# A change to a kernel

A Trainium2 kernel in raw Bass. Each change is traced through the code before it is run; then its result is given, and at the end why.

## The inputs

From the reference program:

~~~python
kernel_name = 'mk_vit_tower_d1_tok_img256_94b556'
~~~

The reference program's inputs, by name, type and shape:

~~~text
x: float32 [8, 3, 512, 512]
L0_tok_Wp: float32 [768, 256]
L0_tok_bp: float32 [256]
L0_tok_W1: float32 [2, 256]
L0_tok_b1: float32 [256]
L0_tok_W2: float32 [256, 256]
L0_tok_b2: float32 [256]
L0_attn_ln_gamma: float32 [256]
L0_attn_ln_beta: float32 [256]
L0_attn_W_qkv: float32 [768, 256]
L0_attn_W_gate: float32 [256, 256]
L0_attn_b_gate: float32 [256]
L0_attn_W_final: float32 [256, 256]
L0_attn_b_final: float32 [256]
L0_ffn_W1: float32 [256, 1024]
L0_ffn_b1: float32 [1024]
L0_ffn_Wg: float32 [1024, 8]
L0_ffn_bg: float32 [8]
L0_ffn_Wd: float32 [8, 1024, 256]
L0_ffn_bd: float32 [8, 256]
~~~

## The kernel

This version passes the check below. Parts that the changes do not touch are left out, as marked.

~~~python
from contextlib import ExitStack
import concourse.bass as bass
from concourse import mybir
F32 = mybir.dt.float32
F32R = mybir.dt.float32r
I32 = mybir.dt.int32
ALU = mybir.AluOpType
ACT = mybir.ActivationFunctionType
AX_X = mybir.AxisListType.X
P = 128
IMAGES = 8
TOKENS = 1024
TILES = TOKENS // P
ALL_TILES = IMAGES * TILES
D = 256
DC = D // P
KC = 3 * 16 * 16 // P
HALF = TOKENS // 2
HEADS, HD = 8, 32
GROUPS = HEADS // 4
STEPS = HEADS * TILES
HID = 1024
HC = HID // P
EXPERTS = 8
SLOTS = ALL_TILES + EXPERTS
# ... lines 26 to 30 left out
G_STEPS = STEPS // GROUPS
PR = 8
SR = 2
O_BANK, SPARE = 4, 6
EPS = 1e-5
SCALE = float(HD) ** -0.5
def vit_layer_kernel(nc, x, w_patch, pos_in, pos_w1, pos_w2, pos_bias, ln_gamma, ln_beta, w_qk, w_v,
# ... lines 38 to 42 left out
    with ExitStack() as ctx:
        def sem(name):
            return ctx.enter_context(nc.semaphore(name))
        def tensor(stack, name, shape, dt=F32):
            return stack.enter_context(nc.sbuf_tensor(name, shape, dt))
        ps = ctx.enter_context(nc.psum_tensor("ps", [P, 8, 512], F32))
        ident = tensor(ctx, "ident", [P, P])
        wf1 = tensor(ctx, "wf1", [P, 2, DC, HID], F32R)
        bf1 = tensor(ctx, "bf1", [P, HC])
        ones = tensor(ctx, "ones", [P, P], F32R)
        logits = tensor(ctx, "logits", [P, ALL_TILES, EXPERTS])
        up = tensor(ctx, "up", [P, P])
        rnk = tensor(ctx, "rnk", [P, EXPERTS])
        brt = tensor(ctx, "brt", [P, EXPERTS])
        sst = tensor(ctx, "sst", [P, SLOTS])
        tid = tensor(ctx, "tid", [P, ALL_TILES])
        col = tensor(ctx, "col", [P, P])
        sa = ExitStack()
        wp = tensor(sa, "wp", [P, KC, D])
        wqk = tensor(sa, "wqk", [P, DC, 2 * D])
        wv = tensor(sa, "wv", [P, DC, D])
        wg = tensor(sa, "wg", [P, DC, D])
        wfin = tensor(sa, "wfin", [P, DC, D])
        wr = tensor(sa, "wr", [P, HC, 32])
        posb = tensor(sa, "posb", [P, TILES, D])
        vecs = tensor(sa, "vecs", [P, 3, DC])
        gamma, beta, bgate = vecs[:, 0, :], vecs[:, 1, :], vecs[:, 2, :]
        hbgate = tensor(sa, "hbgate", [P, DC])
        bfin = tensor(sa, "bfin", [P, D])
        pick = tensor(sa, "pick", [P, EXPERTS])
        xt = tensor(sa, "xt", [P, 2, KC, P])
        hres = tensor(sa, "hres", [P, 2, TILES, D])
        a = tensor(sa, "a", [P, TILES, D])
# ... lines 76 to 90 stand in the diff
        gate = tensor(sa, "gate", [P, DC, TOKENS])
        staged = tensor(sa, "staged", [P, STAGED, HALF])
        turned = ExitStack()
        nt = tensor(turned, "nt", [P, DC, TOKENS])
        pr = tensor(turned, "pr", [P, PR, TOKENS])
        turned.close()
        rear = ExitStack()
        nt_high = tensor(rear, "nt_high", [P, DC, TOKENS], F32R)
        nt_low = tensor(rear, "nt_low", [P, DC, TOKENS], F32R)
        lt = tensor(rear, "lt", [P, 4, HALF])[:, 0, :]
        ht = tensor(rear, "ht", [P, HC, HALF])
        rear.close()
        posin = pr[0:3, 0, :]
        posw1 = pr[0:3, 1, 0:D]
        sa.close()
# ... lines 106 to 110 left out
        wd = tensor(sc, "wd", [P, 2, EXPERTS, HC, D], F32R)
        bd = tensor(sc, "bd", [P, EXPERTS, D], F32R)
        sb = ExitStack()
        wd_raw = tensor(sb, "wd_raw", [P, WD_BUFFERS, HC // 2, D])
# ... lines 115 to 129 left out
        place_f = tensor(sb, "place_f", [P, ALL_TILES])
        low_i = tensor(sb, "low_i", [P, ALL_TILES], I32)
        bd_raw = tensor(sb, "bd_raw", [EXPERTS, D])
        bd_parts = tensor(sb, "bd_parts", [EXPERTS, 2, D], F32R)
        sb.close()
        hg = tensor(sc, "hg", [P, 2, 2, HC, P], F32R)
# ... lines 136 to 145 stand in the diff
                     "row_in4 row_in5 gt_mm hg_high hg_low y_mm y_ready y_out0 y_out1 slots_in").split():
# ... lines 147 to 153 stand in the diff
        wd_in = [S[f"wd_in{i}"] for i in range(WD_BUFFERS)]
        def wd_piece(part, m):
# ... lines 156 to 164 stand in the diff
        def hold(eng, name, value):
            if not isinstance(value, int):
                value = eng.to_reg(value)
# ... lines 168 to 178 stand in the diff
                body(j)
        QK1_AT = {m: divmod(m, 2) for m in range(8)}
        EMBED_AT = {8 + m: divmod(m, 3) for m in range(24)}
        GATE_AT = {G_STEPS + 3 + m: divmod(m, 2) for m in range(4)}
        TURN_AT = {G_STEPS + 7 + j: j for j in range(8)}
        QK0_AT = {G_STEPS + 17 + 3 * j + c: (j, c) for j in range(4) for c in range(2)}
        LOW1_AT = {k + 2: j for k, (j, c) in QK1_AT.items() if c == 1}
        LOW0_AT = {k + 2: j for k, (j, c) in QK0_AT.items() if c == 1}
        NORM_AT = {2 + t: t for t in range(TILES)}
        SCALE_AT = {4 * i + 4: i for i in range(15) if i != 7}
        WEIGH_AT = {k: [(i, j) for i in range(15) if i != 7 for j in range(4)
                        if k == min(4 * i + 5 + j // 2 * 2, (i // TILES + 1) * G_STEPS - 1)] for k in range(STEPS)}
        assert max(EMBED_AT) < G_STEPS and max(LOW0_AT) < STEPS
# ... lines 192 to 205 stand in the diff
            def load_rest(b):
                for t in range(2, TILES):
                    hold(sp, "emb_mm", b * TILES + t - 1)
                    load_tile(b, t)
            def store_hidden(b, u):
                hf, kg, t = u // 8, u // 4 % 2, u % 4
                hold(sp, "hu_read", b * 16 + u + 1)
                sp.dma_start(rows_view[b, :, 4 * hf + t, kg * HALF:(kg + 1) * HALF], staged[:, u % STAGED, :]
                             ).then_inc(row_out[u % STAGED], 16)
            def load_stack(b, g, rear):
# ... lines 216 to 233 stand in the diff
                    for t in range(2):
                        hold(sp, "emb_mm", b * TILES + 7 + t)
                        load_tile(b + 1, t)
                    load_rest(b + 1)
                load_stack(b, 1, before)
                if before:
                    for u in range(4, 16):
                        store_hidden(b - 1, u)
            over_images(sp, image)
            for u in range(16):
                store_hidden(IMAGES - 1, u)
            sp.wait_ge(S["lg_done"], 2 * IMAGES)
            sp.wait_ge(S["h_out"], 16 * IMAGES)
            for i in range(STAGED):
                sp.wait_ge(row_out[i], 16 * IMAGES * 16 // STAGED)
            sp.dma_start(bd_raw[:], b_down).then_inc(S["bd_raw_in"], 16)
            def load_down(j):
                for i in range(WD_BUFFERS):
                    hold(sp, "wd_low", j * WD_BUFFERS + i + 1 - WD_BUFFERS)
                    sp.dma_start(wd_raw[:, i], w_down[j * WD_BUFFERS + i]).then_inc(wd_in[i], 16)
            over_pairs(sp, WD_PIECES // WD_BUFFERS, load_down)
            sp.wait_ge(S["bd_low"], 1)
            sp.wait_ge(S["bd_zero"], 1)
            for part in range(2):
                for e in range(EXPERTS):
                    sp.dma_start(bd[part:part + 1, e, :].bitcast(F32), bd_parts[e:e + 1, part, :].bitcast(F32)
                                 ).then_inc(S["bd_in"], 16)
            for i in range(2):
                sp.wait_ge(y_out[i], 16 * (SLOTS // 2))
        @block.gpsimd
# ... lines 264 to 281 stand in the diff
                                        ).then_inc(S["ha_ready"], 1)
# ... lines 283 to 298 stand in the diff
            nc.gpsimd.tensor_tensor(bd_parts[:, 1], bd_raw[:], bd_parts[:, 0].bitcast(F32), ALU.subtract
                                    ).then_inc(S["bd_low"], 1)
            def split_down(j):
                for i in range(WD_BUFFERS):
                    m = j * WD_BUFFERS + i
                    hold(pool, "wd_high", m + 1)
                    nc.gpsimd.tensor_tensor(wd_piece(1, m), wd_raw[:, i], wd_piece(0, m).bitcast(F32), ALU.subtract
# ... lines 306 to 308 left out
            pool.wait_ge(S["h_out"], 16 * IMAGES)
            pool.wait_ge(S["bd_in"], 16 * 2 * EXPERTS)
            for i in range(STAGED):
                pool.wait_ge(row_out[i], 16 * IMAGES * 16 // STAGED)
# ... lines 313 to 326 left out
                scatter_rows(s)
                if 1 <= s <= SLOTS - RING:
                    gather_rows(s + RING - 1)
        @block.tensor
        def _(pe):
# ... lines 332 to 353 stand in the diff
                    last = mm(spare(t)[:, 0:D], xt[:, t % 2, k, :], wp[:, k, :], start=(k == 0), stop=(k == KC - 1))
                if part == 2:
# ... lines 356 to 362 stand in the diff
                for t in range(4):
                    last = nc.tensor.transpose(spare(j)[:, t * P:(t + 1) * P],
                                               src[:, 4 * hf + t, c * P:(c + 1) * P], ident[:])
                last.then_inc(S["tr_mm"], 1)
            def project(b, g, j, c):
                hf, w = j // 2, j % 2
                if j >= 2 and c == 0:
                    wait(pe, "qk_lo", b * 8 + 4 * g + j - 1)
                last = mm(spare(j), wqk[:, c, w * D + g * P:w * D + (g + 1) * P],
                          nt[:, c, hf * HALF:(hf + 1) * HALF], start=(c == 0), stop=(c == DC - 1))
                if c == DC - 1:
# ... lines 374 to 381 stand in the diff
                    last = mm(ps[:, 2 * (k % SR) + j, :], stq[:, hh, i * P:(i + 1) * P],
                              stk[:, hh, j * 512:(j + 1) * 512], start=True, stop=True)
                last.then_inc(S["score_mm"], 1)
            def weigh(b, gi, j):
                i = gi % TILES
                if j == 0:
                    wait(pe, "vs_ready", b * 16 + gi + 1)
                    if i == 0:
                        wait(pe, "og_ready", b * 4 + 2 * (gi // TILES))
                for hh in range(4):
                    last = mm(ps[32 * hh:32 * hh + 32, O_BANK + j // 2, (j % 2) * D:(j % 2 + 1) * D], vs[:, gi % 2, hh, :],
                              pr[:, (4 * gi + hh) % PR, j * D:(j + 1) * D],
                              start=(i == 0 and j % 2 == 0), stop=(i == TILES - 1), skip_group_check=True)
                if j == 3:
                    last.then_inc(S["pv_mm"], 1)
            def values(b, pair):
                if pair == 0:
                    wait(pe, "qk_lo", b * 8 + 4)
                for j in (2 * pair, 2 * pair + 1):
                    if j >= 2:
                        wait(pe, "v_read", b * 4 + j - 1)
                    for t in range(2):
                        for c in range(DC):
                            last = mm(spare(j)[:, t * D:(t + 1) * D], nt[:, c, (2 * j + t) * P:(2 * j + t + 1) * P],
                                      wv[:, c, :], start=(c == 0), stop=(c == DC - 1), skip_group_check=True)
                    last.then_inc(S["v_mm"], 1)
            def gates(b, c2, hf, c):
                last = mm(spare(hf), wg[:, c, c2 * P:(c2 + 1) * P],
                          at[:, c, hf * HALF:(hf + 1) * HALF], start=(c == 0), stop=(c == DC - 1))
                if c == DC - 1:
                    last.then_inc(S["g_mm"], 1)
            def final(b):
                wait(pe, "og_ready", b * 4 + 4)
                for j in range(4):
                    if j >= 2:
                        wait(pe, "fin_h", b * 4 + j - 1)
                    elif isinstance(b, int) and b == IMAGES - 1:
                        wait(pe, "g_tanh", b * 4 + 3 + j)
                    else:
                        wait(pe, "v_read", b * 4 + 7 + j)
                    for t in range(2):
                        for c in range(DC):
                            last = mm(spare(j)[:, t * D:(t + 1) * D], gate[:, c, (2 * j + t) * P:(2 * j + t + 1) * P],
                                      wfin[:, c, :], start=(c == 0), stop=(c == DC - 1), skip_group_check=True)
                    last.then_inc(S["fin_mm"], 1)
            def norm_turn(b, exps):
                wait(pe, "xn_ready", b + 1)
                for j in range(4):
                    hf, c = j // 2, j % 2
                    if j % 2 == 0:
                        wait(pe, "exp_done", exps - 1 + j // 2)
                    for t in range(4):
                        last = nc.tensor.transpose(ps[:, j, t * P:(t + 1) * P],
                                                   n[:, 4 * hf + t, c * P:(c + 1) * P], ident[:])
                    last.then_inc(S["xt_mm"], 1)
            def hidden(b, hf, k, bank):
                half = slice(hf * HALF, (hf + 1) * HALF)
                for c in range(DC):
# ... lines 440 to 442 left out
                    last = mm(spare(bank), w_low, nt_high[:, c, half], start=False, stop=(c == DC - 1))
                last.then_inc(S["ff_mm"], 1)
            def partial_logits(b, hf, bank):
                wait(pe, "ff_act", b * 16 + 8 * hf + 8)
                for k in range(HC):
                    cg = 32 * (k % 4)
                    last = mm(spare(bank)[cg:cg + 32, :], wr[:, k, :], ht[:, k, :], start=(k < 4), stop=(k >= 4))
                last.then_inc(S["lg_mm"], 1)
            def turn_logits(b, hf, bank):
                wait(pe, "lt_ready", b * 2 + hf + 1)
                for t in range(4):
                    last = mm(spare(bank)[:, t * EXPERTS:(t + 1) * EXPERTS], lt[:, t * P:(t + 1) * P], pick[:],
                              start=True, stop=True)
                last.then_inc(S["lg2_mm"], 1)
            def turn_hidden(b, u):
# ... lines 458 to 461 left out
                for q in range(4):
                    last = nc.tensor.transpose(ps[:, u % 4, q * P:(q + 1) * P],
                                               ht[:, 4 * kg + q, t * P:(t + 1) * P], ident[:])
                last.then_inc(S["hu_mm"], 1)
            def router(b):
# ... lines 467 to 480 left out
                        wait(pe, "lg_done", b * 2 + 1)
                    else:
                        wait(pe, "ff_act", b * 16 + 8 + (k - 1 if k > 2 else 1))
                    hidden(b, 1, k, 1 if k == 1 else k)
                    turn_hidden(b, 4 + k)
# ... lines 486 to 503 stand in the diff
                    for j in range(4):
                        weigh(b - 1, 15, j)
                values(b, 1)
                if before:
                    final(b - 1)
                for j in range(2):
                    if before:
# ... lines 511 to 513 left out
                    for c in range(DC):
                        gates(b, 0, j, c)
                for k in range(STEPS):
                    if k == G_STEPS:
                        if after:
                            wait(pe, "emb_h", (b + 1) * TILES + TILES)
                        else:
                            wait(pe, "qk_lo", b * 8 + 8)
                        if before:
                            norm_turn(b - 1, b * STEPS + G_STEPS)
# ... lines 524 to 527 left out
                    if before and k in (G_STEPS, G_STEPS + 1):
                        wait(pe, "hu_read", b * 16 + 2 * (k - G_STEPS) - 2)
# ... lines 530 to 534 left out
                    if k in QK1_AT:
                        j, c = QK1_AT[k]
                        if j < 2 and c == 0:
                            wait(pe, "g_tanh", b * 4 + 1 + j)
                        project(b, 1, j, c)
                    if after and k in EMBED_AT:
                        t, part = EMBED_AT[k]
# ... lines 542 to 549 left out
                    if after and k in TURN_AT:
                        if TURN_AT[k] < 2:
                            wait(pe, "g_tanh", b * 4 + 3 + TURN_AT[k])
# ... lines 553 to 564 left out
            pe.wait_ge(S["fin_h"], IMAGES * 4)
# ... lines 566 to 570 left out
            pe.wait_ge(S["hu_read"], 16 * IMAGES)
            oh_flat = oh[:].rearrange("p t e -> p (t e)")
            mm(ps[:, 0, :], up[:], oh_flat, start=True, stop=True)
            mm(ps[:, 1, :], ones[:].bitcast(F32), oh_flat, start=True, stop=True).then_inc(S["r_mm"], 1)
            def sort(j, first, last):
                for i in range(2):
                    wait(pe, "val_ready", j * 2 + i + 1)
                    for t in range(8):
                        done = mm(ps[:, 2, 0:2 * SLOTS], row_hot[:, i, t, :], slot_val[:, i, t],
                                  start=(first and i == 0 and t == 0), stop=(last and i == 1 and t == 7),
                                  skip_group_check=True)
# ... lines 582 to 589 left out
            def turn_rows(s):
                for c in range(2):
# ... lines 592 to 594 left out
                    for q in range(4):
                        last = nc.tensor.transpose(ps[:, 2 * (s % 2) + c, q * P:(q + 1) * P],
                                                   rows[:, s % RING, (4 * c + q) * P:(4 * c + q + 1) * P], ident[:])
                    last.then_inc(S["gt_mm"], 1)
            def expert_rows(s):
                wait(pe, "y_ready", s - 1)
                e = pe.value_load(slot_expert[0:1, s:s + 1], min_val=0, max_val=EXPERTS - 1)
                o = ps[:, 4 + s % 2, 0:D]
                for k in range(HC):
                    if k % 4 == 0:
                        wait(pe, "hg_low", 2 * s + k // 4 + 1)
                    for h_part, w_part in ((0, 0), (0, 1), (1, 0)):
                        mm(o, hg[:, s % 2, h_part, k, :], wd[:, w_part, bass.ds(e, 1), k, :],
                           start=(k == 0 and h_part == w_part), stop=False)
                mm(o, ones[:], bd[:, bass.ds(e, 1), :], start=False, stop=True).then_inc(S["y_mm"], 1)
# ... lines 610 to 612 left out
                if s + 1 < SLOTS:
                    turn_rows(s + 1)
                expert_rows(s)
        @block.scalar
        def _(act):
# ... lines 618 to 632 stand in the diff
                if w < 2:
                    actv(nt[:, w, hf * HALF:(hf + 1) * HALF], spare(j), ACT.Identity,
                         bias=beta[:, w:w + 1], scale=gamma[:, w:w + 1]).then_inc(S["tr_read"], 1)
                else:
                    actv(at[:, w - 2, hf * HALF:(hf + 1) * HALF], spare(j), ACT.Identity).then_inc(S["tr_read"], 1)
            def high(b, g, j):
# ... lines 639 to 648 stand in the diff
                wait(act, "g_mm", b * 4 + 2 * c + hf + 1)
                actv(gate[:, c, hf * HALF:(hf + 1) * HALF], spare(hf), ACT.Tanh,
                     bias=hbgate[:, c:c + 1], scale=0.5).then_inc(S["g_tanh"], 1)
            def stage_hidden(b, u):
                wait(act, "hu_mm", b * 16 + u + 1)
                if u >= STAGED:
                    wait(act, row_out[u % STAGED], 16 * (b * (16 // STAGED) + u // STAGED))
                actv(staged[:, u % STAGED, :], ps[:, u % 4, :], ACT.Identity).then_inc(S["hu_read"], 1)
            def router(b):
                for j in range(4):
                    wait(act, "xt_mm", b * 4 + j + 1)
                    actv(nt_high[:, j % 2, (j // 2) * HALF:(j // 2 + 1) * HALF], ps[:, j, :], ACT.Identity).then_inc(S["xt_high"], 1)
                for hf in range(2):
                    for k in range(HC):
# ... lines 663 to 667 left out
                        actv(ht[:, k, :], spare(bank), ACT.Gelu, bias=bf1[:, k:k + 1]).then_inc(S["ff_act"], 1)
                        if hf == 1 or k >= 4:
                            stage_hidden(b, 8 * hf + k - 4)
                for u in range(12, 16):
                    stage_hidden(b, u)
            for j in range(8):
# ... lines 674 to 679 stand in the diff
                    wait(act, "vs_ready", b * 16)
                    actv(v[:, 2 * j:2 * j + 2, :].rearrange("p t d -> p (t d)"), spare(j), ACT.Identity,
                         scale=0.5).then_inc(S["v_read"], 1)
                if before:
                    wait(act, "fin_mm", b * 4)
                for hf in range(2):
                    gated_tanh(b, 0, hf)
                for k in range(STEPS):
                    if k == G_STEPS and before:
                        router(b - 1)
                    wait(act, "max_done", b * STEPS + k + 1)
                    if before and k == G_STEPS + 2:
                        wait(act, "lg2_mm", b * 2)
                    if before and k == G_STEPS + 4:
# ... lines 694 to 696 left out
                    actv(pr[:, k % PR, :], ps[:, 2 * (k % SR):2 * (k % SR) + 2, :].rearrange("p a n -> p (a n)"),
                         ACT.Exp, bias=nmax[:, k % 16:k % 16 + 1], accum_out=rsum[:, k % 16:k % 16 + 1]
                         ).then_inc(S["exp_done"], 1)
# ... lines 700 to 711 left out
            router(IMAGES - 1)
            act.wait_ge(S["r_exp"], 1)
            actv(ee[:], ee[:], ACT.Exp).then_inc(S["r_exp"], 1)
            act.wait_ge(S["bd_raw_in"], 16)
            actv(bd_parts[:, 0], bd_raw[:], ACT.Identity).then_inc(S["bd_high"], 1)
            def high_down(j):
                for i in range(WD_BUFFERS):
                    wait(act, wd_in[i], j * 16 + 16)
                    actv(wd_piece(0, j * WD_BUFFERS + i), wd_raw[:, i], ACT.Identity).then_inc(S["wd_high"], 1)
            over_pairs(act, WD_PIECES // WD_BUFFERS, high_down)
            act.wait_ge(S["wd_low"], WD_PIECES)
            for s in range(SLOTS):
                for c in range(2):
# ... lines 725 to 727 left out
                    actv(hg[:, s % 2, 0, 4 * c:4 * c + 4, :].rearrange("p k n -> p (k n)"),
                         ps[:, 2 * (s % 2) + c, :], ACT.Identity).then_inc(S["hg_high"], 1)
        @block.vector
        def _(dve):
            V = nc.vector
# ... lines 733 to 744 stand in the diff
                last.then_inc(S[f"stats{ln}"], 1)
                hold(dve, f"stats{ln}", b + 1)
                for t in range(TILES):
# ... lines 748 to 774 stand in the diff
                V.scalar_tensor_tensor(
                    qk[:, w, 1, hf * HALF:(hf + 1) * HALF], spare(j), SCALE if w == 0 else 1.0,
                    qk[:, w, 0, hf * HALF:(hf + 1) * HALF].bitcast(F32), ALU.mult, ALU.subtract
                ).then_inc(S["qk_lo"], 1)
            def scale_v(b, gi):
                g, i = gi // TILES, gi % TILES
                col = (4 * gi) % 16
                wait(dve, "exp_done", b * STEPS + 4 * gi + 4)
                V.reciprocal(rinv[:, gi % 2, :], rsum[:, col:col + 4]).then_inc(S["rinv_done"], 1)
                wait(dve, "rinv_done", b * 16 + gi + 1)
                wait(dve, "pv_mm", b * 16 + gi - 1)
                V.tensor_tensor(vs[:, gi % 2], v[:, i, g * P:(g + 1) * P].rearrange("p (a d) -> p a d", a=4),
                                rinv[:, gi % 2, :, None].broadcast_to([P, 4, HD]), ALU.mult).then_inc(S["vs_ready"], 1)
            def gated(b, g):
                wait(dve, "pv_mm", b * 16 + 8 * (g + 1))
                wait(dve, "g_tanh", b * 4 + 2 * (g + 1))
                for j in range(2):
                    piece = gate[:, g, j * 512:(j + 1) * 512]
                    V.scalar_tensor_tensor(piece, piece, 1.0, ps[:, O_BANK + j, :], ALU.add, ALU.mult
                                           ).then_inc(S["og_ready"], 1)
            def added(b, par):
# ... lines 796 to 804 left out
            def norm_3(b, par, t):
                if t == 0:
                    wait(dve, "tr_mm", b * 8 + 16 if not isinstance(b, int) or b < IMAGES - 1 else b * 8 + 8)
                    hold(dve, "rstd3", b + 1)
                last = V.tensor_scalar(n[:, t, :], hres[:, par, t, :], mv[:, 2, t, 0:1], rstd[:, 2, t:t + 1],
                                       ALU.subtract, ALU.mult)
                if t == TILES - 1:
                    last.then_inc(S["xn_ready"], 1)
            def low_norm(b):
                for j in range(4):
                    piece = slice((j // 2) * HALF, (j // 2 + 1) * HALF)
                    wait(dve, "xt_high", b * 4 + j + 1)
                    V.tensor_tensor(nt_low[:, j % 2, piece], ps[:, j, :], nt_high[:, j % 2, piece].bitcast(F32), ALU.subtract
                                    ).then_inc(S["xt_read"], 1)
            def logit_sums(b, hf):
                wait(dve, "lg_mm", b * 2 + hf + 1)
                if hf == 1:
                    wait(dve, "lg2_mm", b * 2 + 1)
                V.tensor_copy(lt, spare(0)).then_inc(S["lt_ready"], 1)
            def keep_logits(b, hf):
                wait(dve, "lg2_mm", b * 2 + hf + 1)
# ... lines 826 to 838 stand in the diff
                    gated(b - 1, 1)
                    added(b - 1, 1 - par)
                    stats_3(b - 1, 1 - par)
                for k in range(STEPS):
                    if k == G_STEPS:
                        scale_v(b, 7)
                        if before:
# ... lines 846 to 857 stand in the diff
                                 ps[:, 2 * (k % SR):2 * (k % SR) + 2, :].rearrange("p a n -> p (a n)"),
                                 AX_X, negate=True).then_inc(S["max_done"], 1)
                    if before and k == G_STEPS + 1:
                        logit_sums(b - 1, 1)
                    if before and k == G_STEPS + 2:
# ... lines 863 to 865 left out
                    if before and k in NORM_AT:
                        norm_3(b - 1, 1 - par, NORM_AT[k])
                    if k in LOW1_AT:
                        low(b, 1, LOW1_AT[k])
                    if after and k in EMBED_AT and EMBED_AT[k][1] == 2:
                        embedded(b + 1, 1 - par, EMBED_AT[k][0])
# ... lines 872 to 874 left out
            last_b, last_par = IMAGES - 1, (IMAGES - 1) % 2
# ... lines 876 to 891 left out
            dve.wait_ge(S["lg_done"], 2 * IMAGES)
            dve.wait_ge(S["h_out"], 16 * IMAGES)
            for i in range(STAGED):
                dve.wait_ge(row_out[i], 16 * IMAGES * 16 // STAGED)
            link(V.tensor_tensor(logits[:], logits[:], brt[:, None, :].broadcast_to(wide), ALU.add))
            link(V.reduce_max(red[:, 0, :], logits[:], AX_X))
            V.tensor_tensor(ee[:], logits[:], red[:, 0, :, None].broadcast_to(wide), ALU.subtract).then_inc(S["r_exp"], 1)
# ... lines 899 to 904 left out
            V.tensor_tensor(oh[:], oh[:], red[:, 3, :, None].broadcast_to(wide), ALU.is_equal).then_inc(S["r_oh"], 1)
# ... lines 906 to 950 left out
            V.tensor_copy(slot_prob[:], ps[:, 2, SLOTS:2 * SLOTS]).then_inc(S["slots_in"], 1)
# ... lines 952 to 958 left out
            def expert_sum(s):
                stream = rows[:, s % RING, HID:ROW]
                wait(dve, "y_mm", s + 1)
                V.scalar_tensor_tensor(stream, ps[:, 4 + s % 2, 0:D], slot_prob[:, s:s + 1], stream,
                                       ALU.mult, ALU.add).then_inc(S["y_ready"], 1)
# ... lines 964 to 968 left out
def kernel(**inputs):
# ... lines 970 to 980 left out
    pos_in = np.stack([np.repeat(grid, 32), np.tile(grid, 32), np.ones(TOKENS, f32)])
    w_qkv = a["L0_attn_W_qkv"].T
    router = np.concatenate([a["L0_ffn_Wg"], np.zeros((HID, 32 - EXPERTS), f32)], 1)
    pick = np.tile(np.concatenate([np.eye(EXPERTS, dtype=f32), np.zeros((32 - EXPERTS, EXPERTS), f32)]), (4, 1))
    rank = np.tile((EXPERTS - np.arange(EXPERTS, dtype=f32)), (P, 1))
    tid = (np.arange(ALL_TILES)[None, :] * P + np.arange(P)[:, None] - ALL_TILES * P).astype(f32)
    arrays = {
# ... lines 988 to 1000 left out
        "b_final": c(np.tile(a["L0_attn_b_final"], (P, 1))),
# ... lines 1002 to 1004 left out
        "b_router": c(np.tile(a["L0_ffn_bg"], (P, 1))),
# ... lines 1006 to 1011 left out
        "slot_start": c(np.tile(np.arange(SLOTS, dtype=f32) * P, (P, 1))),
        "column": c(np.tile(np.arange(P, dtype=f32), (P, 1))),
# ... lines 1014 to 1021 left out
~~~

## The check

Each version is built for the chip and then run in the instruction-level simulator with its race detector on. The run must end, and the outputs must be finite and agree with the reference within bounds. A version can fail by a data race, a semaphore race, a deadlock, NaN or inf, wrong values, a read of memory that it has not written, or a refusal by the build. The simulator fills memory that was never written with NaN and refuses most reads of bytes that still belong to an earlier tile.

## Change 1, to the kernel above

~~~diff
--- before.py
+++ after.py
@@ -76,15 +76,15 @@
         n = tensor(sa, "n", [P, TILES, D])
         at = tensor(sa, "at", [P, DC, TOKENS])
         qk = tensor(sa, "qk", [P, 2, 2, TOKENS], F32R)
-        stq = tensor(sa, "stq", [96, 4, TOKENS], F32R)
-        stk = tensor(sa, "stk", [96, 4, TOKENS], F32R)
+        st = tensor(sa, "st", [96, 2, 4, TOKENS], F32R)
+        stq, stk = st[:, 0], st[:, 1]
         v = tensor(sa, "v", [P, TILES, D])
         vs = tensor(sa, "vs", [P, 2, 4, HD])
         bst = tensor(sa, "bst", [P, 3, TILES, 6])
         mv = tensor(sa, "mv", [P, 3, TILES, 2])
         rstd = tensor(sa, "rstd", [P, 3, TILES])
         vare = tensor(sa, "vare", [P, 3, TILES])
-        half_neg = tensor(sa, "half_neg", [P, TILES])
+        half_neg = tensor(sa, "half_neg", [P, 2, TILES])
         nmax = tensor(sa, "nmax", [P, 16])
         rsum = tensor(sa, "rsum", [P, 16])
         rinv = tensor(sa, "rinv", [P, 2, 4])
@@ -136,10 +136,10 @@
         rows = tensor(sc, "rows", [P, RING, ROW])
         sc.close()
         S = {}
-        for name in ("consts setup pos_in pos_mm pos_relu pos_mm2 pos_done x_in0 x_in1 emb_mm emb_h "
-                     "stats1 stats2 stats3 var1 var2 var3 eps1 eps2 eps3 rstd1 rstd2 rstd3 pow_ready "
+        for name in ("consts early setup pos_in0 pos_in1 x_first0 x_first1 x_first2 wp_in pos_mm pos_relu pos_mm2 pos_sum pos_done x_in0 x_in1 emb_mm emb_h "
+                     "stats1 stats3 var1 var3 eps1 eps3 rstd1 rstd3 pow_ready "
                      "a_ready n_ready xn_ready tr_mm tr_read h_sum ha_ready qk_mm qk_hi qk_lo v_mm v_read "
-                     "g_mm g_tanh stack0 stack1 score_mm max_done exp_done rinv_done vs_ready "
+                     "g_mm g_tanh stack00 stack01 stack02 stack03 stack10 stack11 stack12 stack13 score_mm max_done exp_done rinv_done vs_ready "
                      "pv_mm og_ready fin_mm fin_h h_out xt_mm xt_high xt_read ff_mm ff_act lg_mm lt_ready "
                      "lg2_mm lg_done bd_raw_in bd_high bd_low bd_in wd_in0 wd_in1 wd_in2 wd_in3 wd_high wd_low chain r_exp r_oh r_mm slots_ready hot_ready val_ready sort_mm "
                      "wf1_high hu_mm hu_read row_out0 row_out1 row_out2 row_out3 bd_zero row_in0 row_in1 row_in2 row_in3 "
@@ -147,7 +147,10 @@
             S[name] = sem(name)
         def both(name):
             return S[name + "0"], S[name + "1"]
-        x_in, stacked = both("x_in"), both("stack")
+        x_in = both("x_in")
+        stacked = [[S[f"stack{g}{hh}"] for hh in range(4)] for g in range(GROUPS)]
+        qk_parts = qk[:].rearrange("p w a t -> p (w a) t")
+        STACK = ((0, 3, 2), (1, 3, 1), (0, 4, 3))
         y_out = both("y_out")
         row_in = [S[f"row_in{i}"] for i in range(RING)]
         row_out = [S[f"row_out{i}"] for i in range(STAGED)]
@@ -156,9 +159,11 @@
             return wd[:, part].rearrange("p e k d -> p (e k) d")[:, bass.ds(m * (HC // 2), HC // 2), :]
         posr = nt
         posw2 = at[:, 0, 0:DC * D].rearrange("p (c d) -> p c d", c=DC)
-        posbias = at[0:2, 1, 0:D]
-        wf1_in = a[:].rearrange("p (c t) d -> p c (t d)", c=DC)
-        N_CONSTS = 20
+        posbias = at[:, 1, 0:2 * D].rearrange("p (a d) -> p a d", a=2)
+        x_first = pr[:, 2:7].rearrange("p a n -> p (a n)")[:, 0:(TILES - 2) * KC * P].rearrange(
+            "p (t k n) -> p t k n", t=TILES - 2, k=KC)
+        wf1_in = hres[:, 1].rearrange("p (c t) d -> p c (t d)", c=DC)
+        N_CONSTS, N_EARLY = 12, 7
         def wait(eng, name, value):
             if not isinstance(value, int) or value > 0:
                 eng.wait_ge(S[name] if isinstance(name, str) else name, value)
@@ -168,11 +173,8 @@
                 eng.wait_ge(S["setup"], 1)
             wait(eng, name, value)
         def over_images(eng, body):
-            body(0, 0, False, True)
-            with eng.Fori(0, (IMAGES - 2) // 2) as j:
-                body(j * 2 + 1, 1, True, True)
-                body(j * 2 + 2, 0, True, True)
-            body(IMAGES - 1, (IMAGES - 1) % 2, True, False)
+            for b in range(IMAGES):
+                body(b, b % 2, b > 0, b < IMAGES - 1)
         def over_pairs(eng, count, body):
             body(0)
             with eng.Fori(1, count) as j:
@@ -192,14 +194,18 @@
         block = ctx.enter_context(nc.Block())
         @block.sync
         def _(sp):
-            for dst, src in ((posin, pos_in), (posw1, pos_w1), (posw2, pos_w2), (posbias, pos_bias)):
-                sp.dma_start(dst, src).then_inc(S["pos_in"], 16)
-            for dst, src in ((wp[:], w_patch), (ident[:], identity), (vecs[:, 0, :], ln_gamma),
-                             (vecs[:, 1, :], ln_beta), (vecs[:, 2, :], b_gate), (wqk[:], w_qk), (wv[:], w_v),
-                             (wg[:], w_gate), (wfin[:], w_final), (bfin[:], b_final), (wf1_in, w_ffn1),
-                             (bf1[:], b_ffn1), (wr[:], w_router), (pick[:], pick_in), (up[:], upper),
-                             (rnk[:], rank), (brt[:], b_router), (sst[:], slot_start), (tid[:], token_id),
-                             (col[:], column)):
+            for dst, src in ((posin, pos_in), (posw1, pos_w1)):
+                sp.dma_start(dst, src).then_inc(S["pos_in0"], 16)
+            for t in range(2):
+                sp.dma_start(xt[:, t], x[0, t]).then_inc(x_in[t], 16)
+            for t in range(2, TILES):
+                sp.dma_start(x_first[:, t - 2], x[0, t]).then_inc(S[f"x_first{t // 2 - 1}"], 16)
+            for dst, src in ((vecs[:, 0, :], ln_gamma), (vecs[:, 1, :], ln_beta), (vecs[:, 2, :], b_gate),
+                             (ident[:], identity), (wqk[:], w_qk), (wv[:], w_v), (wg[:], w_gate)):
+                sp.dma_start(dst, src).then_inc(S["early"], 16)
+            for dst, src in ((bfin[:], b_final), (wf1_in, w_ffn1), (wfin[:], w_final), (bf1[:], b_ffn1),
+                             (wr[:], w_router), (pick[:], pick_in), (up[:], upper), (rnk[:], rank), (brt[:], b_router),
+                             (sst[:], slot_start), (tid[:], token_id), (col[:], column)):
                 sp.dma_start(dst, src).then_inc(S["consts"], 16)
             def load_tile(b, t):
                 sp.dma_start(xt[:, t % 2], x[b, t]).then_inc(x_in[t % 2], 16)
@@ -216,18 +222,13 @@
                 hold(sp, "qk_lo", b * 8 + 4 * (g + 1))
                 hold(sp, "score_mm", b * STEPS + g * G_STEPS)
                 for hh in range(4):
-                    for r in range(3):
-                        if rear and hh * 3 + r >= 8:
-                            store_hidden(b - 1, hh * 3 + r - 8)
-                        src = slice(32 * hh, 32 * hh + 32)
-                        dst = slice(32 * r, 32 * r + 32)
-                        sp.dma_start(stq[dst, hh, :].bitcast(F32), qk[src, 0, r % 2, :].bitcast(F32)
-                                     ).then_inc(stacked[g], 16)
-                        sp.dma_start(stk[dst, hh, :].bitcast(F32), qk[src, 1, r // 2, :].bitcast(F32)
-                                     ).then_inc(stacked[g], 16)
-            load_tile(0, 0)
-            load_tile(0, 1)
-            load_rest(0)
+                    if rear and hh == 3:
+                        for u in range(4):
+                            store_hidden(b - 1, u)
+                    src = slice(32 * hh, 32 * hh + 32)
+                    for r, (first, end, step) in enumerate(STACK):
+                        sp.dma_start(st[32 * r:32 * r + 32, :, hh, :].bitcast(F32),
+                                     qk_parts[src, first:end:step, :].bitcast(F32)).then_inc(stacked[g][hh], 16)
             def image(b, par, before, after):
                 load_stack(b, 0, False)
                 if after:
@@ -264,18 +265,22 @@
         def _(pool):
             nc.gpsimd.memset(half_neg[:], -0.5).then_inc(S["pow_ready"], 1)
             pool.wait_ge(S["pow_ready"], 1)
-            def root(ln, b):
-                hold(pool, f"var{ln}", b + 1)
-                nc.gpsimd.tensor_scalar(vare[:, ln - 1], mv[:, ln - 1, :, 1], EPS, None, ALU.add
-                                        ).then_inc(S[f"eps{ln}"], 1)
-                wait(pool, f"eps{ln}", b + 1)
-                nc.gpsimd.tensor_tensor(rstd[:, ln - 1], vare[:, ln - 1], half_neg[:], ALU.pow
-                                        ).then_inc(S[f"rstd{ln}"], 1)
+            def root_1(b):
+                hold(pool, "var1", b + 1)
+                nc.gpsimd.tensor_scalar(vare[:, 0], mv[:, 0, :, 1], EPS, None, ALU.add).then_inc(S["eps1"], 1)
+                nc.gpsimd.tensor_scalar(vare[:, 1], mv[:, 0, :, 1], 1.0 + EPS, EPS * EPS, ALU.mult, ALU.add
+                                        ).then_inc(S["eps1"], 1)
+                wait(pool, "eps1", 2 * b + 2)
+                nc.gpsimd.tensor_tensor(rstd[:, 0:2], vare[:, 0:2], half_neg[:], ALU.pow).then_inc(S["rstd1"], 1)
+            def root_3(b):
+                hold(pool, "var3", b + 1)
+                nc.gpsimd.tensor_scalar(vare[:, 2], mv[:, 2, :, 1], EPS, None, ALU.add).then_inc(S["eps3"], 1)
+                wait(pool, "eps3", b + 1)
+                nc.gpsimd.tensor_tensor(rstd[:, 2], vare[:, 2], half_neg[:, 0], ALU.pow).then_inc(S["rstd3"], 1)
             def front(b, par):
-                root(1, b)
-                root(2, b)
+                root_1(b)
                 h = hres[:, par]
-                hold(pool, "n_ready", b + 1)
+                hold(pool, "a_ready", b + 1)
                 nc.gpsimd.tensor_tensor(h, h, a[:], ALU.add).then_inc(S["h_sum"], 1)
                 wait(pool, "h_sum", b + 1)
                 nc.gpsimd.tensor_tensor(h, h, bfin[:, None, :].broadcast_to([P, TILES, D]), ALU.add
@@ -283,16 +288,17 @@
             def store_rear(b, par):
                 hold(pool, "fin_h", b * 4 + 4)
                 nc.gpsimd.dma_start(rows_view[b, :, :, HID:ROW], hres[:, par]).then_inc(S["h_out"], 16)
+            pool.wait_ge(S["consts"], 16 * N_CONSTS)
             front(0, 0)
             def image(b, par, before, after):
                 if before:
-                    root(3, b - 1)
+                    root_3(b - 1)
                 if before:
                     store_rear(b - 1, 1 - par)
                 if after:
                     front(b + 1, 1 - par)
             over_images(pool, image)
-            root(3, IMAGES - 1)
+            root_3(IMAGES - 1)
             store_rear(IMAGES - 1, (IMAGES - 1) % 2)
             pool.wait_ge(S["bd_high"], 1)
             nc.gpsimd.memset(bd[:].bitcast(F32), 0.0).then_inc(S["bd_zero"], 1)
@@ -332,22 +338,39 @@
             mm = nc.tensor.matmul
             def spare(j):
                 return ps[:, SPARE + j % 2, :]
-            pe.wait_ge(S["pos_in"], 16 * 4)
+            def position(t):
+                o = ps[:, 4 + t // 2, (t % 2) * D:(t % 2 + 1) * D]
+                for c in range(DC):
+                    last = mm(o, posr[:, c, t * P:(t + 1) * P], posw2[:, c, :], start=(c == 0), stop=(c == DC - 1),
+                              skip_group_check=True)
+                last.then_inc(S["pos_mm2"], 1)
+            def first_embed(t):
+                if t < 2:
+                    wait(pe, x_in[t], 16)
+                elif t % 2 == 0:
+                    wait(pe, f"x_first{t // 2 - 1}", 32)
+                source = xt[:, t] if t < 2 else x_first[:, t - 2]
+                for k in range(KC):
+                    last = mm(ps[:, t // 2, (t % 2) * D:(t % 2 + 1) * D], source[:, k, :], wp[:, k, :],
+                              start=(k == 0), stop=(k == KC - 1), skip_group_check=True)
+                last.then_inc(S["emb_mm"], 1)
+            pe.wait_ge(S["pos_in0"], 16 * 2)
             for c in range(DC):
                 for hf in range(2):
-                    mm(ps[:, 2 * c + hf, :], posw1[:, c * P:(c + 1) * P], posin[:, hf * HALF:(hf + 1) * HALF],
+                    mm(ps[:, 4 + 2 * c + hf, :], posw1[:, c * P:(c + 1) * P], posin[:, hf * HALF:(hf + 1) * HALF],
                        start=True, stop=True).then_inc(S["pos_mm"], 1)
+            pe.wait_ge(S["wp_in"], 16)
+            for t in range(4):
+                first_embed(t)
+            pe.wait_ge(S["pos_in1"], 16 * 2)
             pe.wait_ge(S["pos_relu"], 4)
-            pe.wait_ge(S["setup"], 1)
-            for t in range(TILES):
-                o = ps[:, 4 + t // 2, (t % 2) * D:(t % 2 + 1) * D]
-                for c in range(DC):
-                    mm(o, posr[:, c, t * P:(t + 1) * P], posw2[:, c, :], start=(c == 0), stop=False, skip_group_check=True)
-                mm(o, ones[0:2, :].bitcast(F32), posbias, start=False, stop=True, skip_group_check=True).then_inc(S["pos_mm2"], 1)
-            pe.wait_ge(S["pos_done"], 4)
+            for t in range(4):
+                position(t)
+                position(t + 4)
+                first_embed(t + 4)
             def embed(b, t, part):
                 if part == 0:
-                    wait(pe, x_in[t % 2], b * 64 + 16 * (t // 2 + 1))
+                    wait(pe, x_in[t % 2], b * 64 - 32 + 16 * (t // 2))
                     if t >= 2:
                         wait(pe, "emb_h", b * TILES + t - 1)
                 for k in range(2 * part, 2 * part + 2):
@@ -356,7 +379,7 @@
                     last.then_inc(S["emb_mm"], 1)
             def turn(b, j):
                 hf, w = j // 4, j % 4
-                wait(pe, "n_ready", b + 1)
+                wait(pe, ("n_ready", "a_ready")[w // 2], b + 1)
                 if j >= 2:
                     wait(pe, "tr_read", b * 8 + j - 1)
                 src, c = (n, a)[w // 2], w % 2
@@ -374,8 +397,8 @@
                     last.then_inc(S["qk_mm"], 1)
             def score(b, k):
                 g, i, hh = k // G_STEPS, (k % G_STEPS) // 4, k % 4
-                if k % G_STEPS == 0:
-                    wait(pe, stacked[g], (b * 24 + 24) * 16)
+                if k % G_STEPS < 4:
+                    wait(pe, stacked[g][hh], (b + 1) * 3 * 16)
                 if k >= SR:
                     wait(pe, "exp_done", b * STEPS + k - SR + 1)
                 for j in range(2):
@@ -486,18 +509,16 @@
                 for u in range(12, 16):
                     turn_hidden(b, u)
             def front_start(b):
-                for t in range(TILES):
-                    for part in range(3):
-                        embed(b, t, part)
-                wait(pe, "emb_h", b * TILES + TILES)
+                wait(pe, "pos_done", 4)
                 for j in range(8):
                     turn(b, j)
                 wait(pe, "tr_read", b * 8 + 8)
                 for j in range(4):
                     for c in range(DC):
                         project(b, 0, j, c)
+            pe.wait_ge(S["early"], 16 * N_EARLY)
+            front_start(0)
             pe.wait_ge(S["consts"], 16 * N_CONSTS)
-            front_start(0)
             def image(b, par, before, after):
                 values(b, 0)
                 if before:
@@ -618,15 +639,13 @@
             actv = nc.scalar.activation
             def spare(j):
                 return ps[:, SPARE + j % 2, :]
+            nc.scalar.dma_start(wp[:], w_patch).then_inc(S["wp_in"], 16)
+            nc.scalar.dma_start(posw2, pos_w2).then_inc(S["pos_in1"], 16)
+            nc.scalar.dma_start(posbias, pos_bias[None, :, :].broadcast_to([P, 2, D])).then_inc(S["pos_in1"], 16)
             for j in range(4):
                 act.wait_ge(S["pos_mm"], j + 1)
-                actv(posr[:, j // 2, (j % 2) * HALF:(j % 2 + 1) * HALF], ps[:, j, :], ACT.Relu).then_inc(S["pos_relu"], 1)
-            for j in range(4):
-                act.wait_ge(S["pos_mm2"], 2 * j + 2)
-                actv(posb[:, 2 * j:2 * j + 2, :].rearrange("p t d -> p (t d)"), ps[:, 4 + j, :], ACT.Identity
-                     ).then_inc(S["pos_done"], 1)
-            act.wait_ge(S["consts"], 16 * N_CONSTS)
-            actv(wf1[:, 0], wf1_in, ACT.Identity).then_inc(S["wf1_high"], 1)
+                actv(posr[:, j // 2, (j % 2) * HALF:(j % 2 + 1) * HALF], ps[:, 4 + j, :], ACT.Relu).then_inc(S["pos_relu"], 1)
+            act.wait_ge(S["early"], 16 * N_EARLY)
             def turned(b, j):
                 hf, w = j // 4, j % 4
                 wait(act, "tr_mm", b * 8 + j + 1)
@@ -639,10 +658,11 @@
                 hf, w = j // 2, j % 2
                 wait(act, "qk_mm", b * 8 + 4 * g + j + 1)
                 if j == 0:
-                    if g == 0:
-                        wait(act, stacked[1], b * 24 * 16)
-                    else:
-                        wait(act, stacked[0], (b * 24 + 24) * 16)
+                    for hh in range(4):
+                        if g == 0:
+                            wait(act, stacked[1][hh], b * 3 * 16)
+                        else:
+                            wait(act, stacked[0][hh], (b + 1) * 3 * 16)
                 actv(qk[:, w, 0, hf * HALF:(hf + 1) * HALF], spare(j), ACT.Identity,
                      scale=(SCALE if w == 0 else 1.0)).then_inc(S["qk_hi"], 1)
             def gated_tanh(b, c, hf):
@@ -674,6 +694,8 @@
                 turned(0, j)
             for j in range(4):
                 high(0, 0, j)
+            act.wait_ge(S["consts"], 16 * N_CONSTS)
+            actv(wf1[:, 0], wf1_in, ACT.Identity).then_inc(S["wf1_high"], 1)
             def image(b, par, before, after):
                 for j in range(4):
                     wait(act, "v_mm", b * 4 + j + 1)
@@ -733,12 +755,10 @@
             def spare(j):
                 return ps[:, SPARE + j % 2, :]
             V.memset(ones[:].bitcast(F32), 1.0).then_inc(S["setup"], 1)
-            dve.wait_ge(S["consts"], 16 * N_CONSTS)
+            dve.wait_ge(S["pos_in1"], 16 * 2)
+            V.tensor_tensor(posbias[:, 0], posbias[:, 0], posbias[:, 1], ALU.add).then_inc(S["pos_sum"], 1)
+            dve.wait_ge(S["early"], 16 * N_EARLY)
             V.tensor_scalar(hbgate[:], bgate, 0.5, None, ALU.mult).then_inc(S["setup"], 1)
-            dve.wait_ge(S["setup"], 2)
-            dve.wait_ge(S["wf1_high"], 1)
-            V.tensor_tensor(wf1[:, 1], wf1_in, wf1[:, 0].bitcast(F32), ALU.subtract
-                            ).then_inc(S["setup"], 1)
             def stats(src, b, ln):
                 for t in range(TILES):
                     last = V.bn_stats(bst[:, ln - 1, t, :], src[:, t, :])
@@ -748,27 +768,25 @@
                     last = V.bn_aggr(mv[:, ln - 1, t, :], bst[:, ln - 1, t, :])
                 last.then_inc(S[f"var{ln}"], 1)
             def normalise(dst, src, b, ln, done):
-                hold(dve, f"rstd{ln}", b + 1)
+                hold(dve, "rstd1", b + 1)
                 for t in range(TILES):
-                    last = V.tensor_scalar(dst[:, t, :], src[:, t, :], mv[:, ln - 1, t, 0:1],
-                                           rstd[:, ln - 1, t:t + 1], ALU.subtract, ALU.mult)
+                    last = V.tensor_scalar(dst[:, t, :], src[:, t, :], mv[:, 0, t, 0:1], rstd[:, ln - 1, t:t + 1],
+                                           ALU.subtract, ALU.mult)
                 last.then_inc(S[done], 1)
             def embedded(b, par, t):
                 wait(dve, "emb_mm", b * TILES + t + 1)
                 if t == 0:
                     wait(dve, "h_out", b * 16 - 16)
-                V.tensor_tensor(hres[:, par, t, :], spare(t)[:, 0:D], posb[:, t, :], ALU.add).then_inc(S["emb_h"], 1)
+                source = spare(t)[:, 0:D] if b else ps[:, t // 2, (t % 2) * D:(t % 2 + 1) * D]
+                V.tensor_tensor(hres[:, par, t, :], source, posb[:, t, :], ALU.add).then_inc(S["emb_h"], 1)
             def norm_1(b, par):
                 wait(dve, "emb_h", b * TILES + TILES)
                 stats(hres[:, par], b, 1)
-                normalise(a, hres[:, par], b, 1, "a_ready")
-            def stats_2(b):
-                wait(dve, "a_ready", b + 1)
-                stats(a, b, 2)
-            def norm_2(b, before):
+            def norm_2(b, par, before):
                 if before:
                     wait(dve, "xt_mm", b * 4 - 4)
-                normalise(n, a, b, 2, "n_ready")
+                normalise(n, hres[:, par], b, 2, "n_ready")
+                normalise(a, hres[:, par], b, 1, "a_ready")
             def low(b, g, j):
                 hf, w = j // 2, j % 2
                 wait(dve, "qk_hi", b * 8 + 4 * g + j + 1)
@@ -826,13 +844,23 @@
                 V.tensor_copy(logits[:, bass.ds(b * TILES + 4 * hf, 4), :],
                               spare(hf)[:, 0:4 * EXPERTS].rearrange("p (t e) -> p t e", e=EXPERTS)
                               ).then_inc(S["lg_done"], 1)
+            dve.wait_ge(S["pos_sum"], 1)
+            dve.wait_ge(S["setup"], 2)
+            for t in range(4):
+                wait(dve, "pos_mm2", 2 * t + 2)
+                for half in (t, t + 4):
+                    last = V.tensor_tensor(posb[:, half, :], ps[:, 4 + half // 2, (half % 2) * D:(half % 2 + 1) * D],
+                                           posbias[:, 0], ALU.add)
+                last.then_inc(S["pos_done"], 1)
+            wait(dve, "pos_done", 4)
             for t in range(TILES):
                 embedded(0, 0, t)
             norm_1(0, 0)
-            stats_2(0)
-            norm_2(0, False)
+            norm_2(0, 0, False)
             for j in range(4):
                 low(0, 0, j)
+            dve.wait_ge(S["wf1_high"], 1)
+            V.tensor_tensor(wf1[:, 1], wf1_in, wf1[:, 0].bitcast(F32), ALU.subtract).then_inc(S["setup"], 1)
             def image(b, par, before, after):
                 if before:
                     scale_v(b - 1, 15)
@@ -846,12 +874,11 @@
                             low_norm(b - 1)
                         if after:
                             norm_1(b + 1, 1 - par)
-                            stats_2(b + 1)
                         if before:
                             logit_sums(b - 1, 0)
                             keep_logits(b - 1, 0)
                         if after:
-                            norm_2(b + 1, before)
+                            norm_2(b + 1, 1 - par, before)
                         gated(b, 0)
                     wait(dve, "score_mm", b * STEPS + k + 1)
                     V.reduce_max(nmax[:, k % 16:k % 16 + 1],
~~~

### Trace

1. The hunks in order.
- `stq`/`stk` become views of one `st` [96,2,4,1024]; `half_neg` gains a dim of 2.
- New semaphores `early`, `pos_in0/1`, `x_first0..2`, `wp_in`, `pos_sum`, eight `stackGH`; the `*2` statistics semaphores go.
- New `qk_parts`, `STACK`; `posbias` is [P,2,D] in `at[:,1]`; `x_first` in `pr[:,2:7]`; `wf1_in` moves from `a` to `hres[:,1]`; counts 12 and 7.
- `over_images` is unrolled.
- SP: loads regrouped; stack loads 3 per head.
- Pool: `root_1`, `root_3`; `front` holds on `a_ready`; a `consts` wait.
- PE: `position` (banks 4-7), `first_embed` (banks 0-3), new `x_in` count, waits in `turn`, `score`, `front_start`.
- ACT: three DMAs; Relu reads banks 4-7; `posb` copies removed; `wf1` copy moved later.
- DVE: bias sum, `posb` adds, `n` and `a` both from `hres`, `wf1[:,1]` moved later.

2. Counts. `early` has 7 DMAs and `consts` 12, as the constants say. `x_first`: t=2,3 →0; 4,5→1; 6,7→2, each waited at 32, the full count. Its size is 6·6·128 = 4608 ≤ 5·1024 elements; `posin` and `posw1` lie in `pr[:,0]`, `pr[:,1]`, outside it. `posr = nt` precedes `pr` inside `turned`, so no overlap. Semaphores grow by about 8.

3. `x_in`. Image 0 gives 16 on each. For b=1, t=0: 64−32+0 = 32, the second load on `x_in0`; t=7: 32+48 = 80 = 16+4·16. For b=2, t=0: 96. b=7, t=7: 448−32+48 = 464 = 16+7·64. The reload of `xt` holds on `emb_mm ≥ 7+t`, which follows the eight `first_embed` increments. Consistent.

4. `STACK`. `qk_parts` index: 0=q_hi, 1=q_lo, 2=k_hi, 3=k_lo. (0,3,2)→{0,2}; (1,3,1)→{1,2}; (0,4,3)→{0,3}. The old code had q part r%2 = 0,1,0 and k part r//2 = 0,0,1; they match. Each `stacked[g][hh]` gets 48 per image; `score` waits (b+1)·48 at k%32<4, where hh=k%4. `high` waits for all four. The stores u=0..3 still precede u=4..16. Partitions come from dim 0 on both DMA sides.

5. PE and PSUM at the start. Position matmuls write banks 4-7; ACT reads bank 4+j after `pos_mm ≥ j+1`. `first_embed(0..3)` writes banks 0,1 meanwhile, a different pair. `position` runs after `pos_relu ≥ 4`. Its order is position(0), position(4), embed(4), position(1), position(5), embed(5), position(2), position(6), embed(6), position(3), position(7), embed(7). Banks and columns:
- position(0): bank 4, columns 0:256; position(4): bank 6, 0:256.
- position(1): bank 4, 256:512; position(5): bank 6, 256:512.
- position(2): bank 5, 0:256; position(6): bank 7, 0:256.
- position(3), position(7): banks 5, 7, 256:512.
Each group finishes before the next `start=True` in its bank, so clearing the written-bits harms no open sum.

6. DVE reads of those banks. `wait(dve, "pos_mm2", 2 * t + 2)` at t=0 is 2, met after position(0) and position(4). DVE then reads bank 4 columns 0:256 and bank 6 columns 0:256. What orders these reads against position(1) and position(5), which write the other halves of banks 4 and 6 on all 128 partitions? Between position(4) and position(1) PE executes only `first_embed(4)`, whose wait is `x_first1 ≥ 32`, a DMA count. No PE wait on `pos_done` appears until `front_start`. DVE waits for `pos_mm2 ≥ 4` only at t=1, after its t=0 reads. So the reads and the writes are unordered both ways. At t=2 (`pos_mm2 ≥ 6`) it repeats: DVE reads banks 5 and 7 while position(3), position(7) write them. The Trainium skill, "PSUM — Partial Sum Buffer", states that two engines on one bank and quadrant collide even at disjoint columns, and that guarding must go by bank. The removed ACT loop waited `2 * j + 2` with tile order 0..7, so a bank was complete before it was read; the new interleave loses that. The bytes are disjoint, the bank is shared: a PSUM bank conflict.

7. Timing of it. DVE first needs `pos_sum ≥ 1`, `early ≥ 112` and `setup ≥ 2`. The `early` loads are issued on SP after the six `x_first` loads, so on a given schedule DVE may start after PE has finished. That changes when the accesses happen, and adds no ordering: `early` is incremented by DMAs and carries nothing about PE.

8. `embedded(0,0,t)`. After `pos_done ≥ 4`, DVE has seen `pos_mm2 ≥ 8`. Matmuls complete in program order by the same skill page, so embed(0..6) are done; only embed(7), bank 3 columns 256:512, may be in flight. `embedded(0,0,6)` waits `emb_mm ≥ 7` and reads bank 3 columns 0:256. Nothing orders it after embed(7) completes. A second unordered same-bank pair, later than step 6.

9. `front_start`. `turn` writes `spare(j)`, banks 6, 7, after `pos_done ≥ 4`, when DVE has read them. `n_ready` follows `emb_h ≥ 8` through `norm_1`, so scores into banks 0-3 follow those reads. `posbias` and `posw2` in `at` are overwritten by `turned` (w≥2) after `tr_mm`, which follows `pos_done`. `x_first` is overwritten by Exp only after later scores. `ident`, `wqk`, gamma are covered by `early`. These close.

10. `wf1_in` in `hres[:,1]`. Written by the `consts` DMA; read by ACT after `consts ≥ 192`, and by DVE after `wf1_high ≥ 1`. First overwritten by `embedded(1,1,0)` on DVE. ACT's read is ordered through `wf1_high`. Against DVE's own subtract there is queue order and many instructions between; `hold` waits only `setup ≥ 1`, and whether some line waits `setup ≥ 3` is among the lines left out.

11. The norm algebra. a = (h−m)/√(v+ε) has mean 0 and variance v/(v+ε). A second norm gives (h−m)/√((v+ε)(v/(v+ε)+ε)) = (h−m)/√(v(1+ε)+ε²), which is `vare[:,1]`. `eps1` gets 2 per image, waited at 2b+2. `rstd[:,0:2]`, `vare[:,0:2]` and `half_neg[:]` are all [P,2,8].

12. New order of `n` then `a`. Pool's `h += a` holds on `a_ready ≥ b+1`, put on the last DVE read of `hres`. `turn` waits `n_ready` for w<2 and `a_ready` for w≥2. The overwrite of `a` for image b+1 comes in image b at k=32, after scores that follow the turns of image b on PE. `n` keeps `xt_mm ≥ b·4−4`; since `low_norm(b−1)` precedes it on DVE, the reads by `norm_turn` are done. No cycle shows: Pool's `consts` wait depends on DMAs alone.

13. Operands. ACT may issue plain DMAs; the `pos_bias` source repeats along partitions, and the Trainium skill, "DMA: Bandwidth & Descriptors", allows a repeating source. The slice [2,D] matches the old `at[0:2,1,0:D]`. The `posb` add has one PSUM input. With integer b, how `hold` ends for integers depends on lines 166-169, which appear to skip the register path.

14. Weighing. Counts, indices and algebra agree, and no build refusal follows from the printed lines. The first fault is step 6: DVE reads banks 4 and 6 with no order against PE writes to the same banks, then banks 5 and 7, then bank 3 in step 8. The lack of order holds on every schedule; a real overlap in time is only possible, and the bytes are disjoint, so a check that goes by address or by actual overlap would let it through. The forecast is a data race reported as a PSUM bank conflict.

Verdict before the run: it fails with a data race (chance of passing: 30 in 100).

### Result

The version failed with a data race.

~~~text
PsumBankConflict: PSUM bank conflict (core 0): DVE READ(ps) and the earlier PE WRITE(ps) both use PSUM bank 4, partitions 0-31, and nothing orders them: the earlier instruction is PE instruction #40 and engine DVE is only synchronized with PE instructions through #32.
Prior Instruction I-1599 :  PE Matmult out=[dt.float32@ps_set+2304:[[4096, 128], [1, 256]]] in=[dt.float32@at_set+256:[[2048, 128], [1, 256]], dt.float32@nt_set+1152:[[2048, 128], [1, 128]]] start_tensor_calc=False stop_tensor_calc=True tile_size=(128, 128) tile_position=(0, 0)  update:S[pos_mm2]++1
Current Instruction I-22960 : DVE TensorTensor wait:S[pos_mm2]>=2 out=[dt.float32@posb_set:[[2048, 128], [1, 256]]] in=[dt.float32@ps_set+2048:[[4096, 128], [1, 256]], dt.float32@at_set+1024:[[2048, 128], [1, 256]]] op=AluOpType.add 
~~~

## Trying a fix

Step 6 found this fault: PE instruction #40 is position(1)'s closing matmul into bank 4, while DVE's `pos_mm2` >= 2 reaches only #32, position(4)'s last. A repair can count whole banks: 4, then 8. Step 8's slip in bank 3 can be cured with `emb_mm` counted the same way.

~~~diff
--- before.py
+++ after.py
@@ -775,5 +775,5 @@
                 last.then_inc(S[done], 1)
             def embedded(b, par, t):
-                wait(dve, "emb_mm", b * TILES + t + 1)
+                wait(dve, "emb_mm", b * TILES + t + 1 if b else t // 2 * 2 + 2)
                 if t == 0:
                     wait(dve, "h_out", b * 16 - 16)
@@ -848,5 +848,5 @@
             dve.wait_ge(S["setup"], 2)
             for t in range(4):
-                wait(dve, "pos_mm2", 2 * t + 2)
+                wait(dve, "pos_mm2", 4 * (t // 2) + 4)
                 for half in (t, t + 4):
                     last = V.tensor_tensor(posb[:, half, :], ps[:, 4 + half // 2, (half % 2) * D:(half % 2 + 1) * D],
~~~

At `pos_mm2` 4 banks 4 and 6 are complete, and at 8 banks 5 and 7. Image 0 then reads banks 0 to 3 only after both of their embeds, at `emb_mm` 2, 4, 6 and 8. PE waits for no DVE work before reaching these counts, so no cycle arises. The main risk is a later fault that the first one hid, perhaps around `wf1_in` or a left-out line. Chance of passing: 82 in 100.

The patched version passed the check.

The run confirms that both edits together pass; the patched version was not run on a chip. The `emb_mm` edit was not tested alone. The patch cures the fault and keeps the interleaved tile order. It gives up the overlap of DVE's reads of one tile pair with the matmuls of the next pair in the same banks. At t=0 the bank 4 read also waits for `position(5)`, slightly more than that bank needs. Counting whole banks is one repair and not the only one: a PE wait for DVE's reads before the second half of a bank is written would order the two engines as well; it was not run.

## Why change 1 failed

The deciding rule comes from the Trainium skill, "PSUM — Partial Sum Buffer": two engines must be ordered per bank and quadrant, even at disjoint columns. Before the change the count `2 * j + 2` was safe, because tiles ran 0..7 and each pair of increments filled one bank. By that page a chip raises `PSUM_COLLISION` and the read can return wrong data whenever the two accesses overlap in time; whether they do on a chip is not run.

The trace in hindsight. Step 6 decided it. Step 2's "grow by about 8" recounts to 9: sixteen names come in and seven go. The result settles step 14's doubt: the check goes by bank and by missing order, so disjoint bytes did not pass. It also bears out step 7, since the PE write came earlier in the run and was still reported. Step 8's bank 3 pair is in the code, but the failing run stopped before it; the patched version orders it. Step 10 rested on left-out lines for `setup` ≥ 3. Its "`hold` waits only `setup ≥ 1`" does not hold in the unrolled image loop: `eng.wait_ge(S["setup"], 1)` stands under `if not isinstance(value, int)`, so an integer count skips it, and `embedded` uses `wait`, not `hold`. Step 13's reading of `hold` for integers is right, and those lines are printed. Step 3 overstates one count: `emb_mm` ≥ 7 at t=0 asks for seven `first_embed` increments, not eight, which still covers the reads of `xt` by tiles 0 and 1. The reload itself does follow all eight, because `load_stack(b, 0, False)` ahead of it on SP holds on `qk_lo`. Step 4's "u=4..16" ends at 15.

To carry over. When a change reorders matmuls whose outputs share a PSUM bank as halves, recompute for each reader's semaphore count which halves are finished. Every TensorE write to that bank in the quadrants being read, including writes to the columns not read, must be ordered either before the read, by the count or by another wait, or after it.
